# A change to a kernel

A Trainium2 kernel in raw Bass. Each change is traced through the code before it is run; then its result is given, and at the end why.

## The inputs

From the reference program:

~~~python
kernel_name = 'mk_flamingo_gated_d1_seqx_r4_f06d11'
~~~

The reference program's inputs, by name, type and shape:

~~~text
x: float32 [128, 128, 256]
ctx_768: float32 [128, 128, 192]
mask_BxS2_bf1: bool [128, 128]
g_xattn: float32 [1]
g_ffn: float32 [1]
L0_xattn_Wq: float32 [256, 256]
L0_xattn_Wk: float32 [192, 256]
L0_xattn_Wv: float32 [192, 256]
L0_xattn_Wo: float32 [256, 256]
L0_ffn_W1: float32 [1024, 256]
L0_ffn_b1: float32 [1024]
L0_ffn_W2: float32 [256, 1024]
L0_ffn_b2: float32 [256]
~~~

## The kernel

This version passes the check below. Parts that the changes do not touch are left out, as marked.

~~~python
from contextlib import ExitStack
import concourse.bass as bass
from concourse import mybir
F32 = mybir.dt.float32
F16 = mybir.dt.float16
BF16 = mybir.dt.bfloat16
I32 = mybir.dt.int32
U8 = mybir.dt.uint8
ACT = mybir.ActivationFunctionType
ALU = mybir.AluOpType
AX = mybir.AxisListType
HEADS = 16
# ... lines 13 to 18 left out
class Group:
    def __init__(self, half, parity):
        self.half, self.parity = half, parity
    def after(self, k):
        s = self.parity + k
        return Group(self.half + s // 2, s % 2)
    @property
    def n(self):
        return self.half * 2 + self.parity
    def batch(self, b):
        return self.half * 4 + (2 * self.parity + b)
def bass_gated_cross_attention_ternary_ffn(
    nc: bass.Bass, x, ctx_in, mask, g_xattn, g_ffn, wq, wk, wv, wo, w1, b1, w2, b2, out
):
    B, S, D = x.shape
    C = ctx_in.shape[2]
    FF = w1.shape[0]
# ... lines 36 to 42 stand in the diff
    UNITS = HEADS // UH
    VW = 2 * HD + 1
    VC = 48
    SK = 64
    FB = FF // P
    QB = 4
    NQ = B // QB
    SCALE = float(HD) ** -0.5
    HR = 3 * HD
    SR = HR + 2
    RB = 64
    RK = 64
    MOVES = 4
# ... lines 56 to 62 stand in the diff
    with ExitStack() as top:
        def sem(name):
            return top.enter_context(nc.semaphore(name))
        def sb(name, shape, dt, where=top):
            return where.enter_context(nc.sbuf_tensor(name, shape, dt))
        xres = sb("xres", [P, B, D], F32)
        ident = sb("ident", [P, P], F32)
        ident16 = sb("ident16", [P, P], F16)
        ones = sb("ones", [P, P], F32)
        gates = sb("gates", [P, 4], F32)
        stats = sb("stats", [P, QB, 6], F32)
        meanvar = sb("meanvar", [P, QB, 2], F32)
        rstd = sb("rstd", [P, 3, QB], F32)
        norm = sb("norm", [P, 2, QB], F32)
# ... lines 77 to 114 stand in the diff
        w2_raw = sb("w2_raw", [P, KD, FF], F32, two)
        w_neg = sb("w_neg", [P, FB * D], F16, two)
        w1_t = sb("w1_t", [P, FB, D], F16, two)
        w2_t = sb("w2_t", [P, KD, FF], F16, two)
        w1T = sb("w1T", [P, KD, FF], F16, two)
# ... lines 120 to 129 left out
        bank = [top.enter_context(nc.psum_tensor(f"bank{i}", [P, 512], F32)) for i in range(8)]
        tr_bank, pj_bank = bank[0], bank[1]
        sm_bank, st_bank, pv_bank = bank[2:4], bank[4:6], bank[6:8]
        yt_bank, h_bank = bank[0:2], bank[2:4]
        y_bank = [bank[4:6], bank[6:8]]
        consts_set, k_rows_set = sem("consts_set"), sem("k_rows_set")
        pads_set = sem("pads_set")
        weights_in = sem("weights_in")
# ... lines 138 to 141 left out
        mask_copied = sem("mask_copied")
        mask_counted = sem("mask_counted")
# ... lines 144 to 170 stand in the diff
        w_transposed, wT_copied = sem("w_transposed"), sem("wT_copied")
        b2_scaled = sem("b2_scaled")
# ... lines 173 to 179 left out
        def move_parts(sp, g, b, parts, src, dst, moved):
            for r, part in zip((0, HD, 2 * HD, RB), parts):
                sp.dma_start(dst[g.parity][r:r + HD, b], src[:, part, b]).then_inc(moved[b], 16)
        def move_heads(sp, g, b, split, free):
            if free is not None:
                sp.wait_ge(scored, free)
            sp.wait_ge(q_split, split)
            move_parts(sp, g, b, (0, 1, 0, 0), q16[g.parity], q_rows, q_moved)
            sp.wait_ge(k_split, split)
# ... lines 189 to 194 left out
        def load_ctx(sp, g):
            sp.dma_start(ctx_sb[g.parity][:], ctx_v[:, bass.ds(g.batch(0), 2), :]).then_inc(
                ctx_loaded[g.parity], 16)
        def sp_group(sp, g, left):
            first = isinstance(g.half, int) and g.n == 0
# ... lines 200 to 209 left out
            if left >= 3:
                sp.wait_ge(ctx_transposed, split1)
                load_ctx(sp, g.after(3))
            if left >= 1:
                move_heads(sp, g.after(1), 1, split1, scored_before)
            move_max(sp, g, 1, max_b1)
            if left >= 2:
# ... lines 217 to 263 stand in the diff
            n = g.batch(b) * UNITS + u
            if not (isinstance(n, int) and n < 2):
# ... lines 266 to 277 left out
        def transpose_max(pe, g, b, tr_free):
# ... lines 279 to 282 left out
            pe.transpose(tr_bank[0:2 * HEADS, 0:S // 2].bitcast(F16), smax16[:, b, :],
                         ident16[:]).then_inc(max_transposed, 1)
# ... lines 285 to 302 left out
        def weigh(pe, g, b, u):
            n = g.batch(b)
            half, c0 = u // 2, u % 2 * UH
            pe.wait_ge(prob_split, n * UNITS + (u + 1))
            if b == 0 and u == 0:
# ... lines 308 to 321 stand in the diff
                pe.wait_ge(*busy)
            pe.wait_ge(norm_done, 2 * n + 2)
            for k in range(KD):
# ... lines 325 to 338 stand in the diff
            pe.wait_ge(consts_set, NC_SETS)
            pe.wait_ge(mask_f32, 1)
            pe.transpose(st_bank[0][:, 0:B], maskT, ident[:]).then_inc(mask_transposed, 1)
            pe.wait_ge(mask_copied, 1)
            pe.matmul(st_bank[1][:, 0:B], ones[:], vmask[:], start=True, stop=True).then_inc(mask_counted, 1)
# ... lines 344 to 351 stand in the diff
            pe.wait_ge(q_split, 1)
            for m in range(KD):
                project_k(pe, g0, m)
            tr = transpose_x(pe, g1, tr)
            pe.wait_ge(k_split, 1)
# ... lines 357 to 365 left out
            pe.wait_ge(q_split, 2)
# ... lines 367 to 373 left out
        def pe_group(pe, g, left):
            first = isinstance(g.half, int) and g.n == 0
# ... lines 376 to 396 left out
            if left >= 2:
                pe.wait_ge(q_split, g.n + 3)
# ... lines 399 to 410 left out
            if left >= 1:
                tr = transpose_max(pe, g1, 0, tr)
                if left >= 2:
                    pe.wait_ge(k_split, g.n + 3)
# ... lines 415 to 422 left out
            if left == 0:
                tr = project_out(pe, g.batch(0), tr)
                for u in range(2, UNITS):
# ... lines 426 to 431 stand in the diff
                act.wait_ge(x_transposed, g.n)
            for b in range(2):
                r = 2 * g.parity + b
                act.activation(xln[:, b, :], row_of(g.batch(b)), ACT.Identity, bias=norm[:, 1, r:r + 1],
                               scale=norm[:, 0, r:r + 1]).then_inc(ln_done, 1)
        def copy_xT(act, g):
# ... lines 438 to 464 stand in the diff
                act.wait_ge(weighed, 2 * UNITS * (g.n - 1))
            act.wait_ge(masks_picked, g.n + 1)
            for b in range(2):
                last = act.activation(v16[g.parity][:, b, :, 0:HD],
                                      pj_bank[:, b * D:(b + 1) * D].rearrange("p (h d) -> p h d", h=HEADS),
                                      ACT.Identity, bias=0.0, scale=masks[g.parity][:, b:b + 1])
            last.then_inc(v_high, 1)
        def copy_maxT(act, g, b):
# ... lines 473 to 476 left out
            act.copy(smaxT[b][:],
                     tr_bank[0:2 * HEADS, 0:S // 2].bitcast(F16)).then_inc(maxT_copied, 1)
        def exponentials(act, g, b, u):
            n = g.batch(b) * UNITS + u
            act.wait_ge(scored, n + 1)
            if not (isinstance(n, int) and n < UNITS):
                act.wait_ge(weighed, n - (UNITS - 1))
            act.activation(prob[u][:], st_bank[u % 2][:], ACT.Exp, bias=0.0,
                           scale=masks[g.parity][:, 2 + b:3 + b]).then_inc(exp_done, 1)
        def copy_attnT(act, n):
# ... lines 487 to 499 stand in the diff
            high_k(act, g0)
            copy_xT(act, g1)
# ... lines 502 to 509 left out
        def act_group(act, g, left):
            first = isinstance(g.half, int) and g.n == 0
# ... lines 512 to 539 left out
        def ln_part(dve, i, rows, step, base, ready):
# ... lines 541 to 555 left out
            elif i == LN_PARTS - 1:
                dve.scalar_tensor_tensor(norm[:, 1, :], meanvar[:, :, 0], -1.0, norm[:, 0, :], ALU.mult,
                                         ALU.mult).then_inc(ready, 1)
# ... lines 559 to 569 left out
        def norm_x(dve, half, parts):
            for i in parts:
                if i == 0:
                    dve.wait_ge(x_in, 16 * (half + 1))
                if i == LN_PARTS - 2 and not (isinstance(half, int) and half == 0):
                    dve.wait_ge(ln_done, QB * half)
                rows = [row_of(half * QB + b) for b in range(QB)] if i == 0 else ()
                ln_part(dve, i, rows, ln_step, half * (LN_PARTS - 1), ln_ready)
        def seed_x(dve, half, i):
# ... lines 579 to 594 left out
            else:
                dve.wait_ge(seed_step, past * (SEED_PARTS - 1) + 3)
                dve.tensor_scalar(newton[:, 1, :].bitcast(I32), newton[:, 0, :].bitcast(I32), -0.5, RSQRT_SEED,
                                  ALU.mult, ALU.add).then_inc(root_seeded, 1)
                return
            last.then_inc(seed_step, 1)
        def root_x(pool, half, i):
# ... lines 602 to 607 left out
            else:
                pool.wait_ge(root_step, past * (ROOT_PARTS - 1) + (i + 1))
                if i == ROOT_PARTS - 1:
                    pool.tensor_tensor(norm[:, 1, :], norm[:, 0, :], mean, ALU.mult).then_inc(ln_ready, 1)
                    return
                if i == ROOT_PARTS - 2:
                    pool.wait_ge(ln_done, QB * half)
                    last = pool.tensor_tensor(norm[:, 0, :], y, t, ALU.mult)
                elif i % 4 == 1:
                    last = pool.tensor_tensor(t, y, y, ALU.mult)
                elif i % 4 == 2:
                    last = pool.tensor_tensor(t, t, hv, ALU.mult)
                elif i % 4 == 3:
                    last = pool.tensor_tensor(t, t, one5[:], ALU.add)
# ... lines 622 to 638 stand in the diff
            for c, source in ((0, vmask), (2, escale)):
                last = pool.tensor_tensor(masks[g.parity][:, c:c + 2], source[:, bass.ds(g.batch(0), 2)],
                                          ones[:, 0:2], ALU.mult)
# ... lines 642 to 648 stand in the diff
            dve.wait_ge(v_high, g.n + 1)
            for b in range(2):
                last = dve.scalar_tensor_tensor(
                    v16[g.parity][:, b, :, HD:2 * HD],
                    pj_bank[:, b * D:(b + 1) * D].rearrange("p (h d) -> p h d", h=HEADS),
# ... lines 654 to 661 left out
        def round_max(dve, g, b):
            n = g.batch(b)
            dve.wait_ge(max_taken, (n + 1) * UNITS)
            dve.tensor_scalar(smax16[:, b, 0:HEADS], smax[:, b, :], 1.0 / MAX_UNIT, None,
                              ALU.mult).then_inc(max_rounded, 1)
        def low_max(dve, g, b):
            n = g.batch(b)
            dve.wait_ge(max_rounded, n + 1)
            dve.scalar_tensor_tensor(smax16[:, b, HEADS:2 * HEADS], smax[:, b, :], 1.0 / MAX_UNIT,
                                     smax16[:, b, 0:HEADS], ALU.mult, ALU.subtract).then_inc(max_split, 1)
        HB = HEADS // 2
# ... lines 673 to 696 stand in the diff
                dve.memset(v16_all[p][:], 0.0).then_inc(pads_set, 1)
            dve.wait_ge(mask_in, 16)
            dve.tensor_copy(maskT, escale[:].bitcast(U8)[:, 0:B]).then_inc(mask_f32, 1)
            g0, g1 = Group(0, 0), Group(0, 1)
# ... lines 701 to 723 stand in the diff
            norm_x(dve, 1, range(LN_PARTS - 2, LN_PARTS))
            low_q(dve, g1)
            for u in range(UNITS):
# ... lines 727 to 732 left out
        def dve_group(dve, g, left):
            first = isinstance(g.half, int) and g.n == 0
            g1, g2 = g.after(1), g.after(2)
            def norm(i):
                if left == 0:
                    norm_y(dve, Group(0, 0), (i,))
# ... lines 739 to 744 stand in the diff
            norm(1)
            take_max(dve, g, 1, 3)
# ... lines 747 to 760 left out
                take_max(dve, g1, 0, 1)
            norm(6)
# ... lines 763 to 768 stand in the diff
                low_k(dve, g2)
            norm(8)
            if not first:
# ... lines 772 to 787 left out
            read_weighed(dve, g.batch(1), 1, 0)
            normalise(dve, g.batch(1), 1, 0)
# ... lines 790 to 805 stand in the diff
                for u in range(UNITS):
                    low_prob(pool, g, b, u)
                    k = b * UNITS + u
# ... lines 809 to 816 stand in the diff
            with engine.Fori(1, pairs - apart) as i:
                for s in range(2):
                    do(engine, Group(i, s), 2 * apart + 1 - s)
# ... lines 820 to 822 left out
        def over_groups(engine, do, apart=1):
# ... lines 824 to 826 left out
        def sum_weights(dve, i):
            dve.wait_ge(ffn_in, 16 * 2)
            dve.tensor_reduce(wstat[:, i:i + 1], (w1_raw, w2_raw)[i][:].rearrange("p a b -> p (a b)"), AX.X,
                              ALU.add, apply_absolute_value=True).then_inc(w_step, 1)
        def thresholds(dve):
# ... lines 832 to 835 left out
            dve.tensor_scalar(wstat[:, 4:6], wstat[:, 2:4], -1.0, None, ALU.mult).then_inc(w_step, 1)
            dve.wait_ge(w_step, 4)
        def make_ternary(dve, i):
            raw, tern = ((w1_raw, w1_t), (w2_raw, w2_t))[i]
# ... lines 840 to 844 left out
            dve.scalar_tensor_tensor(tern[:].rearrange("p a b -> p (a b)"), flat, wstat[:, 2 + i:3 + i],
                                     w_neg[:], ALU.is_gt, ALU.subtract).then_inc(w_ternary, 1)
        def scale_b2(dve):
            dve.wait_ge(ffn_b2_in, 16)
            dve.tensor_scalar(b2g[:], b2_sb[:], gate_f, None, ALU.mult).then_inc(b2_scaled, 1)
        def prepare_weights_pe(pe):
            pe.wait_ge(w_step, 2)
            pe.matmul(h_bank[0][:, 0:2], ones[:], wstat[:, 0:2], start=True, stop=True).then_inc(w_summed, 1)
# ... lines 853 to 870 left out
        def prepare_weights_act(act):
            flat = [w1T[:, k, :] for k in range(KD)] + [
                w2T[:, 4 * q:4 * q + 4, :].rearrange("p f d -> p (f d)") for q in range(FB // 4)]
            for q, dst in enumerate(flat):
                act.wait_ge(w_transposed, q + 1)
                act.copy(dst, y_bank[0][q % 2][:].bitcast(F16)).then_inc(wT_copied, 1)
# ... lines 877 to 880 left out
        def norm_y(dve, g, parts):
            for i in parts:
                if i == LN_PARTS - 2:
                    if isinstance(g.half, int) and g.n == 0:
                        dve.wait_ge(ln_done, B)
                    else:
                        dve.wait_ge(y_done, QB * g.n)
                rows = [row_of(g.n * QB + b) for b in range(QB)] if i == 0 else ()
                ln_part(dve, i, rows, y_step, g.n * (LN_PARTS - 1), y_ready)
        def apply_y(act, g, batches):
            act.wait_ge(y_ready, g.n + 1)
            if not (isinstance(g.half, int) and g.n == 0):
                act.wait_ge(y_transposed, KD * g.n)
            for b in batches:
                act.activation(yln[:, b, :], row_of(g.n * QB + b), ACT.Identity, bias=norm[:, 1, b:b + 1],
                               scale=norm[:, 0, b:b + 1]).then_inc(y_done, 1)
        def transpose_y(pe, g):
            pe.wait_ge(y_done, QB * (g.n + 1))
            for k in range(KD):
                if not (isinstance(g.half, int) and g.n == 0):
                    pe.wait_ge(y_split, KD * g.n)
# ... lines 902 to 904 left out
        def high_y(act, g):
            for k in range(KD):
                act.wait_ge(y_transposed, KD * g.n + (k + 1))
# ... lines 908 to 928 left out
        def gelu(act, g, f):
            n = g.n * FB + f
            act.wait_ge(h_made, n + 1)
            if not (isinstance(n, int) and n < HBUF):
                act.wait_ge(h_used, n - (HBUF - 1))
            act.activation(hid[f % HBUF][:], h_bank[f % 2][:], ACT.Gelu, bias=b1_sb[:, f:f + 1]).then_inc(gelu_done, 1)
        def low_h(dve, g, f):
            n = g.n * FB + f
            dve.wait_ge(gelu_done, n + 1)
            dve.tensor_tensor(hidl[f % HBUF][:], hid[f % HBUF][:], hid[f % HBUF][:].bitcast(BF16)[:, 1::2],
                              ALU.subtract).then_inc(h_split, 1)
# ... lines 940 to 951 left out
        def pe_step(pe, g, left):
            first = isinstance(g.half, int) and g.n == 0
# ... lines 954 to 967 left out
        def act_step(act, g, left):
            first = isinstance(g.half, int) and g.n == 0
# ... lines 970 to 976 left out
        def add_y(dve, g, batches):
            dve.wait_ge(h_used, FB * (g.n + 1))
# ... lines 979 to 981 left out
            for b in batches:
                o = y_bank[g.parity][b // 2][:, (b % 2) * D:(b % 2 + 1) * D]
                dve.scalar_tensor_tensor(ystage[g.parity][:, b, :], o, gate_f,
                                         xres[:, bass.ds(g.n * QB + b, 1), :].rearrange("p o d -> p (o d)"),
                                         ALU.mult, ALU.add).then_inc(y_added, 1)
        def dve_step(dve, g, left):
            first = isinstance(g.half, int) and g.n == 0
# ... lines 989 to 998 left out
        def pool_step(pool, g, left):
            pool.wait_ge(y_done, QB * (g.n + 1))
            rows = xres[:, bass.ds(g.n * QB, QB), :]
            pool.tensor_tensor(rows, rows, b2g[:].unsqueeze(1).to_broadcast([P, QB, D]), ALU.add).then_inc(biased, 1)
# ... lines 1003 to 1007 left out
        def _(sp):
            sp.dma_start(escale[:].bitcast(U8)[:, 0:S], mask).then_inc(mask_in, 16)
# ... lines 1010 to 1020 stand in the diff
            sp.wait_ge(ln_ready, 1)
            load_x(sp, 1)
            sp.wait_ge(ctx_transposed, 1)
            load_ctx(sp, Group(1, 0))
            sp.wait_ge(pads_set, 4)
            sp.wait_ge(k_rows_set, 3)
# ... lines 1027 to 1032 left out
            sp.wait_ge(k_rows_set, 6)
            move_heads(sp, Group(0, 1), 0, 2, None)
            over_groups(sp, sp_group, 3)
            sp.wait_ge(scored, 2 * UNITS * (NG - 1))
            sp.dma_start(w1_raw[:], w1.rearrange("(f p) d -> p f d", p=P)).then_inc(ffn_in, 16)
            sp.dma_start(w2_raw[:], w2.rearrange("(k p) f -> p k f", p=P)).then_inc(ffn_in, 16)
            sp.wait_ge(x1_done, B)
# ... lines 1040 to 1046 left out
        def _(pool):
            pool.memset(minus1[:], -1.0)
            pool.memset(one5[:], 1.5).then_inc(root_step, 1)
            pool.memset(ident[:], 0.0).then_inc(consts_set, 1)
            pool.wait_ge(consts_set, 2)
            pool.affine_select(out=ident[:], in_=ident[:], compare_op=ALU.not_equal, fill=1.0, base=0,
                               pattern=[[-1, P]], channel_multiplier=1).then_inc(patterns_set, 1)
# ... lines 1054 to 1067 stand in the diff
        @block.tensor
        def _(pe):
            pe_first(pe)
# ... lines 1071 to 1074 left out
        def _(act):
            act_first(act)
            over_groups(act, act_group, 2)
            act.wait_ge(x1_done, B)
# ... lines 1079 to 1083 left out
        def _(dve):
            dve_first(dve)
            over_groups(dve, dve_group, 2)
            dve.wait_ge(x1_done, B)
# ... lines 1088 to 1114 left out
~~~

## The check

Each version is built for the chip and then run in the instruction-level simulator with its race detector on. The run must end, and the outputs must be finite and agree with the reference within bounds. A version can fail by a data race, a semaphore race, a deadlock, NaN or inf, wrong values, a read of memory that it has not written, or a refusal by the build. The simulator fills memory that was never written with NaN and refuses most reads of bytes that still belong to an earlier tile. The race detector takes semaphore waits and drains, with what follows from them, as order. Queue order serves between TensorE's matmuls and transposes, except in the row-tile case below; on another engine it does not order a compute instruction's write after an earlier compute instruction's read, whatever the distance. It also counts as data races, when nothing orders them, two engines on one PSUM bank and 32-partition quadrant, reads included; two matmuls from different row tiles of one tiling mode into one bank and quadrant; and two Pool instructions in which different Q7 cores both read or both write the same 16 partitions, the cores being counted from each operand's start partition. A wait on an engine's compute instruction covers its earlier compute instructions. Most reads of SBUF or PSUM bytes last written under another tensor's name are refused, padding included.

## Change 1, to the kernel above

~~~diff
--- before.py
+++ after.py
@@ -36,7 +36,8 @@
     P = 128
     HD = D // HEADS
     KD = D // P
-    C1 = C - P
+    CK = C // 2
+    WS = 64.0
     T = 2 * S
     NG = B // 2
     UH = 4
@@ -56,7 +57,7 @@
     MAX_UNIT = 64.0
     LAG = 2
     HBUF = 4
-    assert S == P and D == KD * P and 0 < C1 <= P and UH * S == 512 and B % 8 == 0 and FB % HBUF == 0
+    assert S == P and D == KD * P and CK <= P and C == 2 * CK and UH * S == 512 and B % 8 == 0 and FB % HBUF == 0
     x_v = x.rearrange("b s d -> s b d")
     out_v = out.rearrange("b s d -> s b d")
     ctx_v = ctx_in.rearrange("b s c -> s b c")
@@ -77,38 +78,40 @@
         newton = sb("newton", [P, 5, QB], F32)
         minus1, one5 = sb("minus1", [P, QB], F32), sb("one5", [P, QB], F32)
         wstat = sb("wstat", [P, 8], F32)
-        gate_x, gate_f = gates[:, 2:3], gates[:, 3:4]
+        gate_xw, gate_f = gates[:, 0:1], gates[:, 3:4]
         one = ExitStack()
         q_rows, k_rows = [None] * 2, [None] * 2
         for p in range(2):
             q_rows[p] = sb(f"q_rows{p}", [P, 2, HEADS, S], F16, one)
             k_rows[p] = sb(f"k_rows{p}", [P, 2, HEADS, S], F16, one)
-        wq_sb = sb("wq_sb", [P, KD, D], F32, one)
-        wk_sb = sb("wk_sb", [P, 2, D], F32, one)
-        wv_sb = sb("wv_sb", [P, 2, D], F32, one)
-        wo_sb = sb("wo_sb", [P, KD, D], F32, one)
+        wq16 = sb("wq16", [P, 2, KD, D], F16, one)
+        wk16 = sb("wk16", [CK, 2, 2, D], F16, one)
+        wv16 = sb("wv16", [CK, 2, 2, D], F16, one)
+        wo16 = sb("wo16", [P, 2, KD, D], F16, one)
+        vone = sb("vone", [P, HEADS], F32, one)
         vmask = sb("vmask", [P, B], F32, one)
         escale = sb("escale", [P, B], F32, one)
         masks = [sb(f"masks{p}", [P, 4], F32, one) for p in range(2)]
         ctx_sb = [sb(f"ctx_sb{p}", [P, 2, C], F32, one) for p in range(2)]
         xln = sb("xln", [P, 2, D], F32, one)
-        xlnT = sb("xlnT", [P, KD, T], F32, one)
-        ctxT = [sb(f"ctxT{p}", [P, 2, T], F32, one) for p in range(2)]
+        xT16 = sb("xT16", [P, 2, KD, T], F16, one)
+        ctxT16 = [sb(f"ctxT16_{p}", [CK, 2, 2, T], F16, one) for p in range(2)]
         q16 = [sb(f"q16_{p}", [P, 2, 2, KD, S], F16, one) for p in range(2)]
         k16 = sb("k16", [P, 2, 2, KD, S], F16, one)
         v16_all = [sb(f"v16_{p}", [P, 2 * HEADS * VW + VC - VW], F16, one) for p in range(2)]
         v16 = [v[:, 0:2 * HEADS * VW].rearrange("p (b h c) -> p b h c", b=2, h=HEADS) for v in v16_all]
         prob = [sb(f"prob{p}", [P, UH * S], F32, one) for p in range(UNITS)]
-        probl = [sb(f"probl{p}", [P, UH * S], F16, one) for p in range(UNITS)]
         wq_raw = prob[0][:].rearrange("p (k n) -> p k n", k=KD)
-        wk_raw = prob[1][:].rearrange("p (k n) -> p k n", k=2)
+        wk_raw = prob[1][0:CK].rearrange("p (k n) -> p k n", k=2)
+        wv_raw = prob[2][0:CK].rearrange("p (k n) -> p k n", k=2)
+        wo_raw = prob[3][:].rearrange("p (k n) -> p k n", k=KD)
         smax = sb("smax", [P, 2, HEADS], F32, one)
         smax16 = sb("smax16", [P, 2, 2 * HEADS], F16, one)
         smaxT = [sb(f"smaxT{p}", [2 * HEADS, S], F16, one) for p in range(2)]
         rsum = sb("rsum", [P, 2, HEADS], F32, one)
         attn = [sb(f"attn{p}", [P, HEADS, HD], F32, one) for p in range(2)]
-        attnT = sb("attnT", [P, KD, S], F32, one)
-        maskT = attnT[:, 0, :]
+        attnT16 = sb("attnT16", [P, 2, KD, S], F16, one)
+        maskT = attn[0][:].rearrange("p h d -> p (h d)")[:, 0:P]
         one.close()
         two = ExitStack()
         w1_raw = sb("w1_raw", [P, FB, D], F32, two)
@@ -144,27 +147,27 @@
         mask_set = sem("mask_set")
         masks_picked, v_masked = sem("masks_picked"), sem("v_masked")
         gates_in = sem("gates_in")
-        gates_set = sem("gates_set")
+        gates_set, gate_scaled = sem("gates_set"), sem("gate_scaled")
         x_in = sem("x_in")
         ctx_loaded = [sem(f"ctx_loaded{p}") for p in range(2)]
         ln_step = sem("ln_step")
         ln_ready, ln_done = sem("ln_ready"), sem("ln_done")
         seed_step, root_seeded, root_step = sem("seed_step"), sem("root_seeded"), sem("root_step")
-        x_transposed, xT_copied = sem("x_transposed"), sem("xT_copied")
-        ctx_transposed, ctxT_copied = sem("ctx_transposed"), sem("ctxT_copied")
+        x_split, x_transposed, xT_copied = sem("x_split"), sem("x_transposed"), sem("xT_copied")
+        ctx_split, ctx_transposed, ctxT_copied = sem("ctx_split"), sem("ctx_transposed"), sem("ctxT_copied")
         q_made, q_high, q_split = sem("q_made"), sem("q_high"), sem("q_split")
         k_made, k_high, k_split = sem("k_made"), sem("k_high"), sem("k_split")
         v_made, v_high, v_split = sem("v_made"), sem("v_high"), sem("v_split")
         q_moved = [sem(f"q_moved{b}") for b in range(2)]
         k_moved = [sem(f"k_moved{b}") for b in range(2)]
-        weights_permuted = sem("weights_permuted")
+        weights_high, weights_split = sem("weights_high"), sem("weights_split")
         rough_scored, max_taken = sem("rough_scored"), sem("max_taken")
         max_rounded, max_split = sem("max_rounded"), sem("max_split")
         max_transposed, maxT_copied = sem("max_transposed"), sem("maxT_copied")
         max_moved = [sem(f"max_moved{b}") for b in range(2)]
         scored, exp_done, prob_split = sem("scored"), sem("exp_done"), sem("prob_split")
-        weighed, norm_read, norm_done = sem("weighed"), sem("norm_read"), sem("norm_done")
-        attn_transposed, attnT_copied = sem("attn_transposed"), sem("attnT_copied")
+        weighed, sums_taken, norm_done = sem("weighed"), sem("sums_taken"), sem("norm_done")
+        attn_transposed, attnT_high, attnT_split = sem("attn_transposed"), sem("attnT_high"), sem("attnT_split")
         projected, x1_done = sem("projected"), sem("x1_done")
         ffn_in, b1_in, ffn_b2_in = sem("ffn_in"), sem("b1_in"), sem("ffn_b2_in")
         w_step, w_summed, w_ternary = sem("w_step"), sem("w_summed"), sem("w_ternary")
@@ -217,47 +220,66 @@
                 move_heads(sp, g.after(2), 0, split2, scored_b0)
             if left >= 1:
                 move_max(sp, g.after(1), 0, max_b0)
+        def halves(x, part):
+            return x.bitcast(F16)[:, (1, 0)[part]::2]
         def transpose_x(pe, g, tr_free):
             for busy in tr_free:
                 pe.wait_ge(*busy)
-            pe.wait_ge(ln_done, 2 * (g.n + 1))
-            for k in range(KD):
-                for b in range(2):
-                    last = pe.transpose(tr_bank[:, k * T + b * S:k * T + (b + 1) * S],
-                                        xln[:, b, k * P:(k + 1) * P], ident[:])
+            pe.wait_ge(x_split, g.n + 1)
+            for part in range(2):
+                for k in range(KD):
+                    for b in range(2):
+                        o = ((part * KD + k) * 2 + b) * S
+                        last = pe.transpose(tr_bank[:].bitcast(F16)[:, o:o + S],
+                                            halves(xln[:, b, k * P:(k + 1) * P], part), ident16[:])
             last.then_inc(x_transposed, 1)
             return [(xT_copied, g.n + 1)]
         def transpose_ctx(pe, g, tr_free):
             for busy in tr_free:
                 pe.wait_ge(*busy)
-            pe.wait_ge(ctx_loaded[g.parity], 16 * (g.half + 1))
-            for b in range(2):
-                pe.transpose(tr_bank[:, b * S:(b + 1) * S], ctx_sb[g.parity][:, b, 0:P], ident[:])
-            for b in range(2):
-                last = pe.transpose(tr_bank[0:C1, T + b * S:T + (b + 1) * S],
-                                    ctx_sb[g.parity][:, b, P:C], ident[:])
+            pe.wait_ge(ctx_split, g.n + 1)
+            for part in range(2):
+                for k in range(2):
+                    for b in range(2):
+                        o = ((part * 2 + k) * 2 + b) * S
+                        last = pe.transpose(tr_bank[0:CK].bitcast(F16)[:, o:o + S],
+                                            halves(ctx_sb[g.parity][:, b, k * CK:(k + 1) * CK], part), ident16[:])
             last.then_inc(ctx_transposed, 1)
             return [(ctxT_copied, g.n + 1)]
+        SPLIT = ((0, 0), (0, 1), (1, 0))
+        def by_batch(m):
+            return pj_bank[:].rearrange("p (b m s) -> p m b s", m=KD, b=2)[:, m]
+        def typed(x, part):
+            return x.bitcast((BF16, F16)[part])
         def project_q(pe, g, m):
             if m == 0:
                 pe.wait_ge(xT_copied, g.n + 1)
             for k in range(KD):
-                last = pe.matmul(pj_bank[:, m * T:(m + 1) * T], wq_sb[:, k, m * P:(m + 1) * P],
-                                 xlnT[:, k, :], start=(k == 0), stop=(k == KD - 1))
+                for i, (wp, xp) in enumerate(SPLIT):
+                    last = pe.matmul(by_batch(m), wq16[:, wp, k, m * P:(m + 1) * P],
+                                     typed(xT16[:, xp, k, :], xp).rearrange("p (b s) -> p b s", b=2),
+                                     start=(k == 0 and i == 0 and m == 0), stop=(k == KD - 1 and i == 2),
+                                     skip_group_check=True)
             if m == KD - 1:
                 last.then_inc(q_made, 1)
         def project_k(pe, g, m):
             if m == 0:
                 pe.wait_ge(ctxT_copied, g.n + 1)
-            for k, rows in enumerate((P, C1)):
-                last = pe.matmul(pj_bank[:, m * T:(m + 1) * T], wk_sb[0:rows, k, m * P:(m + 1) * P],
-                                 ctxT[g.parity][0:rows, k, :], start=(k == 0), stop=(k == 1))
+            for k in range(2):
+                for i, (wp, xp) in enumerate(SPLIT):
+                    last = pe.matmul(by_batch(m), wk16[:, wp, k, m * P:(m + 1) * P],
+                                     typed(ctxT16[g.parity][:, xp, k, :], xp).rearrange("p (b s) -> p b s", b=2),
+                                     start=(k == 0 and i == 0 and m == 0), stop=(k == 1 and i == 2),
+                                     skip_group_check=True)
             if m == KD - 1:
                 last.then_inc(k_made, 1)
         def project_v(pe, g, b):
-            for k, rows in enumerate((P, C1)):
-                last = pe.matmul(pj_bank[:, b * D:(b + 1) * D], ctxT[g.parity][0:rows, k, b * S:(b + 1) * S],
-                                 wv_sb[0:rows, k, :], start=(k == 0), stop=(k == 1))
+            for k in range(2):
+                for i, (wp, xp) in enumerate(SPLIT):
+                    last = pe.matmul(pj_bank[:, b * D:(b + 1) * D],
+                                     typed(ctxT16[g.parity][:, xp, k, b * S:(b + 1) * S], xp),
+                                     wv16[:, wp, k, :], start=(k == 0 and i == 0 and b == 0),
+                                     stop=(k == 1 and i == 2), skip_group_check=True)
             if b == 1:
                 last.then_inc(v_made, 1)
         def rough_free(pe, g, b, u):
@@ -308,14 +330,15 @@
                 pe.wait_ge(v_masked, g.n + 1)
                 pe.wait_ge(v_split, g.n + 1)
             if u % 2 == 0 and not (isinstance(n, int) and n == 0):
-                pe.wait_ge(norm_read, n * 2 + (half - 1))
+                pe.wait_ge(norm_done, n * 2 + (half - 1))
             for c in range(UH):
                 o = pv_bank[half][:, (c0 + c) * VC:(c0 + c + 1) * VC]
                 first = (b * HEADS + u * UH + c) * VW
                 v = v16_all[g.parity][:, first:first + VC]
                 high = prob[u][:].bitcast(BF16)[:, 2 * c * S + 1:2 * (c + 1) * S:2]
+                low = prob[u][:].bitcast(F16)[:, 2 * c * S:2 * (c + 1) * S:2]
                 pe.matmul(o, high, v, start=True, stop=False)
-                last = pe.matmul(o, probl[u][:, c * S:(c + 1) * S], v, start=False, stop=True)
+                last = pe.matmul(o, low, v, start=False, stop=True)
             last.then_inc(weighed, 1)
         def transpose_attn(pe, n, b, tr_free):
             for busy in tr_free:
@@ -325,14 +348,15 @@
                 last = pe.transpose(tr_bank[:, k * S:(k + 1) * S],
                                     attn[b][:].rearrange("p h d -> p (h d)")[:, k * P:(k + 1) * P], ident[:])
             last.then_inc(attn_transposed, 1)
-            return [(attnT_copied, n + 1)]
+            return [(attnT_split, n + 1)]
         def project_out(pe, n, tr_free):
             for busy in tr_free:
                 pe.wait_ge(*busy)
-            pe.wait_ge(attnT_copied, n + 1)
+            pe.wait_ge(attnT_split, n + 1)
             for k in range(KD):
-                last = pe.matmul(tr_bank[:, 0:D], attnT[:, k, :], wo_sb[:, k, :], start=(k == 0),
-                                 stop=(k == KD - 1))
+                for i, (wp, xp) in enumerate(SPLIT):
+                    last = pe.matmul(tr_bank[:, 0:D], attnT16[:, xp, k, :], wo16[:, wp, k, :],
+                                     start=(k == 0 and i == 0), stop=(k == KD - 1 and i == 2))
             last.then_inc(projected, 1)
             return [(x1_done, n + 1)]
         def pe_first(pe):
@@ -344,8 +368,7 @@
             g0, g1 = Group(0, 0), Group(0, 1)
             pe.wait_ge(ln_done, 2)
             tr = transpose_x(pe, g0, [])
-            pe.wait_ge(weights_in, 16 * 6)
-            pe.wait_ge(weights_permuted, 4)
+            pe.wait_ge(weights_split, 4)
             for m in range(KD):
                 project_q(pe, g0, m)
             tr = transpose_ctx(pe, g0, tr)
@@ -426,6 +449,10 @@
                     weigh(pe, g, 1, u)
                 tr = transpose_attn(pe, g.batch(1), 1, tr)
                 project_out(pe, g.batch(1), tr)
+        def permuted(w, m):
+            return w[:, m * P:(m + 1) * P].rearrange("p (d j) -> p d j", d=HD)
+        def permuted_raw(raw, m):
+            return raw.rearrange("p (j m d) -> p m d j", m=KD, d=HD)[:, m]
         def apply_x(act, g):
             act.wait_ge(ln_ready, g.half + 1)
             if not (isinstance(g.half, int) and g.n == 0):
@@ -438,27 +465,27 @@
             act.wait_ge(x_transposed, g.n + 1)
             if not (isinstance(g.half, int) and g.n == 0):
                 act.wait_ge(q_made, g.n)
-            act.copy(xlnT[:].rearrange("p k t -> p (k t)"), tr_bank[:]).then_inc(xT_copied, 1)
+            act.copy(xT16[:].rearrange("p i k t -> p (i k t)"), tr_bank[:].bitcast(F16)).then_inc(xT_copied, 1)
         def copy_ctxT(act, g):
             act.wait_ge(ctx_transposed, g.n + 1)
             if not (isinstance(g.half, int) and g.n < 2):
                 act.wait_ge(v_made, g.n - 1)
-            act.copy(ctxT[g.parity][:, 0, :], tr_bank[:, 0:T])
-            act.copy(ctxT[g.parity][0:C1, 1, :], tr_bank[0:C1, T:2 * T]).then_inc(ctxT_copied, 1)
-        def by_batch(psum):
-            return psum[:].rearrange("p (m b s) -> p b m s", m=KD, b=2)
+            act.copy(ctxT16[g.parity][:].rearrange("p i k t -> p (i k t)"),
+                     tr_bank[0:CK].bitcast(F16)).then_inc(ctxT_copied, 1)
         def high_q(act, g):
             act.wait_ge(q_made, g.n + 1)
             if not (isinstance(g.half, int) and g.n < 2):
                 for b in range(2):
                     act.wait_ge(q_moved[b], 16 * MOVES * (g.n - 1))
-            act.copy(q16[g.parity][:, 0], by_batch(pj_bank)).then_inc(q_high, 1)
+            act.activation(q16[g.parity][:, 0].rearrange("p b m s -> p (b m s)"), pj_bank[:], ACT.Identity, bias=0.0,
+                           scale=1.0 / WS).then_inc(q_high, 1)
         def high_k(act, g):
             act.wait_ge(k_made, g.n + 1)
             if not (isinstance(g.half, int) and g.n == 0):
                 for b in range(2):
                     act.wait_ge(k_moved[b], 16 * MOVES * g.n)
-            act.copy(k16[:, 0], by_batch(pj_bank)).then_inc(k_high, 1)
+            act.activation(k16[:, 0].rearrange("p b m s -> p (b m s)"), pj_bank[:], ACT.Identity, bias=0.0,
+                           scale=1.0 / WS).then_inc(k_high, 1)
         def high_v(act, g):
             act.wait_ge(v_made, g.n + 1)
             if not (isinstance(g.half, int) and g.n < 2):
@@ -487,13 +514,25 @@
             act.wait_ge(attn_transposed, n + 1)
             if not (isinstance(n, int) and n == 0):
                 act.wait_ge(projected, n)
-            act.copy(attnT[:].rearrange("p k t -> p (k t)"), tr_bank[:, 0:KD * S]).then_inc(attnT_copied, 1)
+            act.copy(attnT16[:, 0].rearrange("p k t -> p (k t)"), tr_bank[:, 0:KD * S]).then_inc(attnT_high, 1)
+        def high_weights(act):
+            act.wait_ge(weights_in, 16 * 4)
+            for i, (raw, w) in enumerate(((wq_raw, wq16), (wk_raw, wk16), (wv_raw, wv16), (wo_raw, wo16))):
+                for k in range(2):
+                    if i >= 2:
+                        last = act.activation(w[:, 0, k, :], raw[:, k, :], ACT.Identity, bias=0.0, scale=WS)
+                        continue
+                    for m in range(KD):
+                        last = act.activation(permuted(w[:, 0, k], m), permuted_raw(raw[:, k], m), ACT.Identity,
+                                              bias=0.0, scale=WS)
+                last.then_inc(weights_high, 1)
         def act_first(act):
             g0, g1 = Group(0, 0), Group(0, 1)
             apply_x(act, g0)
             act.wait_ge(gates_in, 32)
             act.activation(gates[:, 2:4], gates[:, 0:2], ACT.Tanh).then_inc(gates_set, 1)
             copy_xT(act, g0)
+            high_weights(act)
             high_q(act, g0)
             copy_ctxT(act, g0)
             apply_x(act, g1)
@@ -622,17 +661,40 @@
                 else:
                     last = pool.tensor_tensor(y, y, t, ALU.mult)
             last.then_inc(root_step, 1)
+        def low_x(pool, g):
+            pool.wait_ge(ln_done, 2 * (g.n + 1))
+            x = xln[:].rearrange("p b d -> p (b d)")
+            pool.tensor_tensor(x.bitcast(F16)[:, 0::2], x, x.bitcast(BF16)[:, 1::2], ALU.subtract).then_inc(x_split, 1)
+        def low_ctx(pool, g):
+            pool.wait_ge(ctx_loaded[g.parity], 16 * (g.half + 1))
+            x = ctx_sb[g.parity][:].rearrange("p b c -> p (b c)")
+            pool.tensor_tensor(x.bitcast(F16)[:, 0::2], x, x.bitcast(BF16)[:, 1::2], ALU.subtract).then_inc(ctx_split, 1)
+        def low_attn(dve, n):
+            dve.wait_ge(attnT_high, n + 1)
+            dve.tensor_tensor(attnT16[:, 1].rearrange("p k t -> p (k t)"), tr_bank[:, 0:KD * S],
+                              attnT16[:, 0].rearrange("p k t -> p (k t)"), ALU.subtract).then_inc(attnT_split, 1)
         def low_q(dve, g):
             dve.wait_ge(q_high, g.n + 1)
-            for b in range(2):
-                last = dve.tensor_tensor(q16[g.parity][:, 1, b], by_batch(pj_bank)[:, b], q16[g.parity][:, 0, b],
-                                         ALU.subtract)
-            last.then_inc(q_split, 1)
+            dve.scalar_tensor_tensor(q16[g.parity][:, 1].rearrange("p b m s -> p (b m s)"), pj_bank[:], 1.0 / WS,
+                                     q16[g.parity][:, 0].rearrange("p b m s -> p (b m s)"), ALU.mult,
+                                     ALU.subtract).then_inc(q_split, 1)
         def low_k(dve, g):
             dve.wait_ge(k_high, g.n + 1)
-            for b in range(2):
-                last = dve.tensor_tensor(k16[:, 1, b], by_batch(pj_bank)[:, b], k16[:, 0, b], ALU.subtract)
-            last.then_inc(k_split, 1)
+            dve.scalar_tensor_tensor(k16[:, 1].rearrange("p b m s -> p (b m s)"), pj_bank[:], 1.0 / WS,
+                                     k16[:, 0].rearrange("p b m s -> p (b m s)"), ALU.mult,
+                                     ALU.subtract).then_inc(k_split, 1)
+        def low_weights(dve):
+            for i, (raw, w) in enumerate(((wq_raw, wq16), (wk_raw, wk16), (wv_raw, wv16), (wo_raw, wo16))):
+                dve.wait_ge(weights_high, i + 1)
+                for k in range(2):
+                    if i >= 2:
+                        last = dve.scalar_tensor_tensor(w[:, 1, k, :], raw[:, k, :], WS, w[:, 0, k, :], ALU.mult,
+                                                        ALU.subtract)
+                        continue
+                    for m in range(KD):
+                        last = dve.scalar_tensor_tensor(permuted(w[:, 1, k], m), permuted_raw(raw[:, k], m), WS,
+                                                        permuted(w[:, 0, k], m), ALU.mult, ALU.subtract)
+                last.then_inc(weights_split, 1)
         def pick_masks(pool, g):
             if not (isinstance(g.half, int) and g.n < 2):
                 pool.wait_ge(weighed, 2 * UNITS * (g.n - 1))
@@ -642,7 +704,7 @@
             last.then_inc(masks_picked, 1)
             pool.wait_ge(masks_picked, g.n + 1)
             for b in range(2):
-                last = pool.tensor_tensor(v16[g.parity][:, b, :, 2 * HD], ones[:, 0:HEADS],
+                last = pool.tensor_tensor(v16[g.parity][:, b, :, 2 * HD], vone[:],
                                           masks[g.parity][:, b:b + 1].to_broadcast([P, HEADS]), ALU.mult)
             last.then_inc(v_masked, 1)
         def low_v(dve, g):
@@ -673,24 +735,28 @@
         def read_weighed(dve, n, b, half):
             heads = slice(half * HB, (half + 1) * HB)
             dve.wait_ge(weighed, n * UNITS + 2 * (half + 1))
+            pv = pv_bank[half][:, 0:HB * VC].rearrange("p (h c) -> p h c", h=HB)
+            dve.reciprocal(rsum[:, b, heads], pv[:, :, 2 * HD])
+            dve.tensor_reduce(sums_of(half), pv[:, :, 0:2 * HD].rearrange("p h (two d) -> p h d two", two=2), AX.X,
+                              ALU.add).then_inc(sums_taken, 1)
+        def sums_of(half):
+            return pv_bank[half][:, HB * VC:HB * (VC + HD)].rearrange("p (h d) -> p h d", h=HB)
+        def normalise(dve, n, b, half):
+            heads = slice(half * HB, (half + 1) * HB)
+            dve.wait_ge(sums_taken, n * 2 + (half + 1))
             if not (isinstance(n, int) and n < 2):
                 dve.wait_ge(attn_transposed, n - 1)
-            pv = pv_bank[half][:, 0:HB * VC].rearrange("p (h c) -> p h c", h=HB)
-            dve.reciprocal(rsum[:, b, heads], pv[:, :, 2 * HD])
-            dve.tensor_reduce(attn[b][:, heads, :],
-                              pv[:, :, 0:2 * HD].rearrange("p h (two d) -> p h d two", two=2), AX.X,
-                              ALU.add).then_inc(norm_read, 1)
-        def normalise(dve, n, b, half):
-            heads = slice(half * HB, (half + 1) * HB)
-            dve.wait_ge(norm_read, n * 2 + (half + 1))
-            dve.tensor_tensor(attn[b][:, heads, :], attn[b][:, heads, :],
+            dve.tensor_tensor(attn[b][:, heads, :], sums_of(half),
                               rsum[:, b, heads].unsqueeze(2).to_broadcast([P, HB, HD]),
                               ALU.mult).then_inc(norm_done, 1)
         def add_attention(dve, n):
             dve.wait_ge(projected, n + 1)
+            if isinstance(n, int) and n == 0:
+                dve.wait_ge(gate_scaled, 1)
             row = xres[:, bass.ds(n, 1), :].rearrange("p o d -> p (o d)")
-            dve.scalar_tensor_tensor(row, tr_bank[:, 0:D], gate_x, row, ALU.mult, ALU.add).then_inc(x1_done, 1)
+            dve.scalar_tensor_tensor(row, tr_bank[:, 0:D], gate_xw, row, ALU.mult, ALU.add).then_inc(x1_done, 1)
         def dve_first(dve):
+            dve.memset(vone[:], WS)
             dve.memset(ones[:], 1.0).then_inc(consts_set, 1)
             for p in range(2):
                 dve.memset(q_rows[p][32:64].rearrange("p b h s -> p (b h s)"), 0.0).then_inc(pads_set, 1)
@@ -701,23 +767,16 @@
             norm_x(dve, 0, range(LN_PARTS))
             dve.wait_ge(mask_transposed, 1)
             dve.tensor_copy(vmask[:], st_bank[0][:, 0:B]).then_inc(mask_copied, 1)
-            dve.wait_ge(weights_in, 16 * 6)
-            for raw, w in ((wq_raw, wq_sb), (wk_raw, wk_sb)):
-                for k in range(2):
-                    rows = C1 if raw is wk_raw and k == 1 else P
-                    for m in range(KD):
-                        last = dve.tensor_copy(
-                            w[0:rows, k, m * P:(m + 1) * P].rearrange("p (d j) -> p d j", d=HD),
-                            raw[0:rows, k, :].rearrange("p (j m d) -> p m d j", m=KD, d=HD)[:, m])
-                    last.then_inc(weights_permuted, 1)
             dve.wait_ge(mask_counted, 1)
             dve.tensor_scalar(maskT, st_bank[1][:, 0:B], 0.5, None, ALU.is_lt)
             dve.tensor_scalar(escale[:], st_bank[1][:, 0:B], 0.5, SCALE, ALU.is_gt, ALU.mult).then_inc(mask_f32, 1)
             dve.wait_ge(mask_f32, 2)
             dve.tensor_tensor(vmask[:], vmask[:], maskT, ALU.max).then_inc(mask_set, 1)
             dve.wait_ge(mask_set, 1)
+            low_weights(dve)
             low_q(dve, g0)
             dve.wait_ge(gates_set, 1)
+            dve.tensor_scalar(gates[:, 0:1], gates[:, 2:3], 1.0 / WS, None, ALU.mult).then_inc(gate_scaled, 1)
             low_k(dve, g0)
             norm_x(dve, 1, range(0, LN_PARTS - 2))
             low_v(dve, g0)
@@ -739,6 +798,8 @@
                 if g.parity == 0 and left >= 4 and i < SEED_PARTS:
                     seed_x(dve, g.half + 2, i)
             norm(0)
+            if not first:
+                low_attn(dve, g.batch(0) - 2)
             take_max(dve, g, 1, 2)
             if not first:
                 add_attention(dve, g.batch(0) - 2)
@@ -763,6 +824,8 @@
             read_weighed(dve, g.batch(0), 0, 0)
             norm(7)
             normalise(dve, g.batch(0), 0, 0)
+            if not first:
+                low_attn(dve, g.batch(0) - 1)
             if left >= 1:
                 take_max(dve, g1, 0, 2)
             if left >= 2:
@@ -790,16 +853,18 @@
             if left >= 1:
                 low_v(dve, g1)
             if left == 0:
+                low_attn(dve, g.batch(0))
                 sum_weights(dve, 0)
                 add_attention(dve, g.batch(0))
                 read_weighed(dve, g.batch(1), 1, 1)
                 normalise(dve, g.batch(1), 1, 1)
                 sum_weights(dve, 1)
+                low_attn(dve, g.batch(1))
                 add_attention(dve, g.batch(1))
         def low_prob(pool, g, b, u):
             n = g.batch(b) * UNITS + u
             pool.wait_ge(exp_done, n + 1)
-            pool.tensor_tensor(probl[u][:], prob[u][:], prob[u][:].bitcast(BF16)[:, 1::2],
+            pool.tensor_tensor(prob[u][:].bitcast(F16)[:, 0::2], prob[u][:], prob[u][:].bitcast(BF16)[:, 1::2],
                                ALU.subtract).then_inc(prob_split, 1)
         def pool_group(pool, g, left):
             for b in range(2):
@@ -809,8 +874,12 @@
                     if g.parity == 0 and left >= 4 and k >= 1:
                         for i in range(2 * k - 2, 2 * k):
                             root_x(pool, g.half + 2, i)
+                    if b == 0 and u == 0 and left >= 3:
+                        low_ctx(pool, g.after(3))
                     if b == 1 and u == 0 and left >= 1:
                         pick_masks(pool, g.after(1))
+                    if b == 1 and u == 1 and left >= 3:
+                        low_x(pool, g.after(3))
         def over_pairs(engine, do, pairs, apart=1):
             for s in range(2):
                 do(engine, Group(0, s), 2 * pairs - 1 - s)
@@ -1010,11 +1079,9 @@
             load_x(sp, 0)
             load_ctx(sp, Group(0, 0))
             sp.dma_start(wq_raw, wq.rearrange("(k p) n -> p k n", p=P)).then_inc(weights_in, 16)
-            sp.dma_start(wk_raw[:, 0, :], wk[0:P, :]).then_inc(weights_in, 16)
-            sp.dma_start(wk_raw[0:C1, 1, :], wk[P:C, :]).then_inc(weights_in, 16)
-            sp.dma_start(wv_sb[:, 0, :], wv[0:P, :]).then_inc(weights_in, 16)
-            sp.dma_start(wv_sb[0:C1, 1, :], wv[P:C, :]).then_inc(weights_in, 16)
-            sp.dma_start(wo_sb[:], wo.rearrange("(k p) n -> p k n", p=P)).then_inc(weights_in, 16)
+            sp.dma_start(wk_raw, wk.rearrange("(k p) n -> p k n", p=CK)).then_inc(weights_in, 16)
+            sp.dma_start(wv_raw, wv.rearrange("(k p) n -> p k n", p=CK)).then_inc(weights_in, 16)
+            sp.dma_start(wo_raw, wo.rearrange("(k p) n -> p k n", p=P)).then_inc(weights_in, 16)
             load_ctx(sp, Group(0, 1))
             sp.dma_start(gates[:, 0:1], g_xattn.partition_broadcast(P)).then_inc(gates_in, 16)
             sp.dma_start(gates[:, 1:2], g_ffn.partition_broadcast(P)).then_inc(gates_in, 16)
@@ -1054,14 +1121,26 @@
             pool.wait_ge(patterns_set, 1)
             pool.tensor_copy(ident16[:], ident[:]).then_inc(consts_set, 1)
             pool.wait_ge(consts_set, NC_SETS)
-            for p in range(2):
+            def clear_rows(p):
                 for dst in (q_rows, k_rows):
                     pool.memset(dst[p][RB:P].rearrange("p b h s -> p (b h s)"), 0.0).then_inc(k_rows_set, 1)
                 pool.memset(k_rows[p][32:64].rearrange("p b h s -> p (b h s)"), -MAX_UNIT).then_inc(k_rows_set, 1)
+            low_ctx(pool, Group(0, 0))
+            pool.wait_ge(ctx_split, 1)
+            clear_rows(0)
+            pool.wait_ge(k_rows_set, 3)
+            low_x(pool, Group(0, 0))
+            low_ctx(pool, Group(0, 1))
+            pool.wait_ge(x_split, 1)
+            pool.wait_ge(ctx_split, 2)
+            clear_rows(1)
             pool.wait_ge(k_rows_set, 6)
             pool.wait_ge(pads_set, 4)
             pool.wait_ge(mask_set, 1)
             pick_masks(pool, Group(0, 0))
+            low_x(pool, Group(0, 1))
+            low_ctx(pool, Group(1, 0))
+            low_x(pool, Group(1, 0))
             over_groups(pool, pool_group, 2)
             pool.wait_ge(b2_scaled, 1)
             steps(pool, pool_step)
~~~

### Trace

1. Hunks in order.
 - C1 becomes CK = C/2; WS = 64.
 - SBUF: f16 weight pairs, `vone`, `xT16`, `ctxT16`, `attnT16`; `probl` leaves; `wv_raw`, `wo_raw` alias prob[2], prob[3]; `maskT` aliases attn[0].
 - Semaphores: `x_split`, `ctx_split`, `weights_high/split`, `sums_taken`, `attnT_high/split`, `gate_scaled`.
 - PE: f16 transposes of word halves into `tr_bank`; three-term projections into `pj_bank`; `weigh` reads low halves in place and waits `norm_done`; `project_out` waits `attnT_split`.
 - ACT: `high_weights`, scaled `high_q`, `high_k`.
 - Pool: `low_x`, `low_ctx`, in-place `low_prob`, reordered clears. DVE: `low_weights`, `low_attn`, sums kept in the pv banks, gate scaling.
 - SP: four weight loads.

2. Sizes. `UH * S == 512` gives S = 128, UNITS = 4. `wq_raw` folds 512 columns as KD·D, so KD = 2, D = 256, HD = 16. Each old weight tensor took 2048 bytes per partition; `wq16` takes 2·2·256·2 = 2048. `xT16` and `attnT16` also match what they replace. `probl` frees 4·1024 bytes and `vone` adds 64, so space shrinks.

3. Split layout. `x.bitcast(F16)[:, 0::2]` receives x minus `x.bitcast(BF16)[:, 1::2]`. Each element reads word i and writes the low half of word i, leaving the high half intact. `halves(x, part)` takes offset 1 for part 0 (the bf16 bits) and offset 0 for part 1 (f16), agreeing with `typed`. Could bf16 bits seen as f16 be NaN? Only at magnitudes near 2^121; normalised x and ordinary context stay far below.

4. Transposes. Offsets for x are ((part·2+k)·2+b)·128, from 0 to 896, ending at 1024 f16, exactly one bank. Output runs are 128 long with unit step on word boundaries, which the Trainium skill's PSUM page names as the case where 2-byte transposes land at their own addresses. The input step of 2 is on the SBUF side. Context inputs [128, CK] give [CK, 128] at partition 0. `copy_xT` copies the 1024 f16 in the same (i k t) order.

5. Accumulation. `by_batch(m)` covers columns m·128 and 256+m·128, 128 each. Only m=0, k=0, i=0 starts. Does m=1, begun without start, add stale data? The start clears the bits of the whole bank in every quadrant written, as the PSUM page states, and m=1 uses other columns, so its first matmul overwrites and the next five add. `project_v` does the same with b=0 and b=1. `project_out` has one start over one region.

6. Scales. Weights carry 64. q and k are multiplied by `1.0 / WS`, in the high part and in `ALU.mult, ALU.subtract` alike. v keeps 64, and `vone` = 64 makes the sum column 64 times larger too, so `normalise` cancels it. Wo carries 64, and `gates[:, 0:1]` is tanh/64. Nothing is left unbalanced. `pj_bank` order (b m s) matches q16's.

7. Weights. ACT waits `weights_in` 64; four DMAs supply 64. DVE waits `weights_high` 1 to 4, PE waits `weights_split` 4. `wk` is loaded with p=CK, matching context slices k·CK. Does the first exponential overwrite prob[3] while it is read as `wo_raw`? It waits `scored`, which PE reaches only after `weights_split` 4, which follows both ACT's and DVE's reads. Ordered.

8. `maskT` in attn[0]. PE's transpose is followed by `mask_transposed`, DVE's rewrite comes after that wait, and DVE waits `mask_set` before anything writes attn[0]. The tensor name is the same.

9. Pool cores. `clear_rows` memsets start at partition 64, so core 0 writes 64–79, which core 4 writes in `low_ctx`. Between them: `pool.wait_ge(ctx_split, 1)`, then `k_rows_set` 3, then `x_split` 1 and `ctx_split` 2, then `k_rows_set` 6. Inside a clear, starts 64 and 32 (cores 0–1 on 32–63) touch disjoint partitions. `vone` is written before `ones`, whose `consts_set` Pool waits on.

10. Start order. `low_x` of group 0 needs `ln_done` 2: ACT from DVE's norm, with no Pool product involved. `low_ctx` of group 1 needs the SP load, which has no printed wait before it. `low_x` of group 1 needs `apply_x` after `x_transposed` 1. `low_ctx` of group 2 needs `ctx_transposed` 1 through SP. `low_x` of group 2 needs `ln_done` 6; ACT's `apply_x` for it is not printed, so its place in ACT's order is unknown.

11. Steady order. In group g, Pool does `low_ctx` of g+3 after `low_prob` (0,0), and `low_x` of g+3 after (1,1). For g=0 the latter needs `ln_done` 8, which `root_x` part ROOT_PARTS-2 also needs later in that group. For g=1 it is group 4, half 2, whose root finishes in group 0. The guard `left >= 3` stops at the last group. PE's transpose positions are left out. Reuse is closed: `apply_x` waits `x_transposed` and the context load waits `ctx_transposed`, both after the Pool write.

12. pv banks. `weigh` fills columns 0–383; `sums_of` is 384–511. At n=1, u=0, PE waits `norm_done` 1, and at u=2 it waits 2: exactly batch 0's halves, so PE cannot enter a bank that `normalise` still reads. Is `rsum` overwritten while read? The reciprocal for n follows `weighed`, which follows `norm_done` of n−1, covering n−2. `normalise` waits `sums_taken` n·2+half+1, covering the earlier reciprocal, and has one PSUM input. The `attn` reuse wait `attn_transposed` n−1 sits before its only write.

13. `low_attn`. ACT copies and raises `attnT_high`, DVE reads `tr_bank` and raises `attnT_split`, and both the next `tr_bank` user and `project_out` wait for that, so ACT, DVE and PE never share the bank. ACT's next copy waits `projected` n, protecting both parts. Cycle? In group g DVE splits batch(0)−2 ahead of the matching `add_attention`; batch(0)−1 is split after the first `normalise`, with the matching add not printed. At left 0, batch 0 is split before its add, and batch 1 after its last `normalise`. Nothing printed makes DVE wait first on something PE does after `project_out`; PE's middle order is left out.

14. In-place `low_prob`. PE reads odd halves as BF16 and even halves as F16 after `prob_split`. The next exponential waits `weighed` n−3, which covers both reads.

15. Gate. DVE writes `gates[:, 0:1]` after `gates_set`, so after ACT's read. `add_attention` at n=0, reached with integer n in group 1, waits `gate_scaled`; later calls follow it on the same engine.

16. Weighing. No printed line fails. The riskiest new access is `sums_of` inside the bank PE refills, closed by `pe.wait_ge(norm_done, n * 2 + (half - 1))`. The remaining risk is a cycle through unprinted orders of PE, ACT and DVE around `low_x` and `low_attn`. The forecast is a pass.

Verdict before the run: it passes the check (chance of passing: 79 in 100).

### Result

The version passed the check. It also gave the right result on a Trainium2 chip.

## Why change 1 passed

A near version failed with a data race:

~~~text
RaceCondition: Serialization hazard (Pool instruction with Q7 core 4 writing SBUF partitions 64-79 then Pool instruction with Q7 core 0 writing SBUF partitions 64-79): the earlier instruction is Pool instruction #11 and engine Pool is only synchronized with Pool instructions through #10 when the current instruction issues; two Q7 cores both reading, or both writing, the same 16 SBUF partitions at the same time can corrupt data and hang the Pool engine (seen on trn2 hardware). Make the Pool engine wait for the earlier instruction's completion before it issues the current one.
Earlier instruction:
[cut]
~~~

From that version to this one:

~~~diff
--- before.py
+++ after.py
@@ -1127,7 +1127,11 @@
                 pool.memset(k_rows[p][32:64].rearrange("p b h s -> p (b h s)"), -MAX_UNIT).then_inc(k_rows_set, 1)
             low_ctx(pool, Group(0, 0))
+            pool.wait_ge(ctx_split, 1)
             clear_rows(0)
+            pool.wait_ge(k_rows_set, 3)
             low_x(pool, Group(0, 0))
             low_ctx(pool, Group(0, 1))
+            pool.wait_ge(x_split, 1)
+            pool.wait_ge(ctx_split, 2)
             clear_rows(1)
             pool.wait_ge(k_rows_set, 6)
~~~

The near version broke in the Pool engine's opening, where the lines that differ stand. `low_ctx` and `low_x` write all partitions from start 0, so core 4 writes 64–79. The memsets in `clear_rows` on `dst[p][RB:P]` start at 64, so there core 0 writes 64–79. The message states the rule: two Q7 cores writing the same 16 partitions need a completion wait between the two Pool instructions. The Trainium skill's GPSIMD page likewise says that consecutive Pool instructions are no barrier between cores.

The near version ran `low_ctx(pool, Group(0, 0))` straight into `clear_rows(0)`. Its message reports core 4, then core 0, on 64–79, with Pool synchronised only through #10 and the earlier instruction #11. The cut text does not name the pair; it is likely this `low_ctx` and the first `q_rows` memset.

Here `pool.wait_ge(ctx_split, 1)` separates them. `pool.wait_ge(k_rows_set, 3)` covers the reverse turn into `low_x`. `x_split` 1 and `ctx_split` 2 come before `clear_rows(1)`, and the retained `k_rows_set` 6 follows it. The waits count exactly the increments issued: three per `clear_rows`, one per split. Removing any single wait among these was not run. The passing chip run is a separate result.

The trace in hindsight. The forecast was right. Step 9 decided it: it found cores 0 and 4 on 64–79 and named the waits between every turn. Step 16 ranked `sums_of` as the riskiest access, though the near version broke at the Pool turn that step 9 had closed. Steps 10, 11 and 13 rested partly on left-out orders of PE, ACT and DVE; the pass settles their open doubt about a cycle for the tested run.

To carry over. When full-height Pool work is placed beside Pool memsets that start at partition 64, map each operand's partitions to cores from its own start, and check for a completion wait at every turn between the two kinds, in both directions.
